# A change to a kernel

A Trainium2 kernel in raw Bass. Each change is traced through the code before it is run; then its result is given, and at the end why.

## The inputs

From the reference program:

~~~python
kernel_name = 'mk_conv_attn_hybrid_d2_conv_nhwc768_r2_c5be90'
~~~

The reference program's inputs, by name, type and shape:

~~~text
x: float32 [4, 32, 32, 384]
L0_conv_in_proj_w: float32 [384, 384]
L0_conv_conv_w: float32 [192, 1, 3, 3]
L0_conv_conv_b: float32 [192]
L0_conv_x_proj_w: float32 [4, 56, 192]
L0_conv_dt_projs_w: float32 [4, 192, 24]
L0_conv_dt_projs_b: float32 [4, 192]
L0_conv_A_logs: float32 [768, 16]
L0_conv_Ds: float32 [768]
L0_conv_out_norm_g: float32 [192]
L0_conv_out_norm_b: float32 [192]
L0_conv_out_proj_w: float32 [384, 192]
L1_attn_w_qkv: float32 [384, 1152]
L1_attn_b_qkv: float32 [1152]
L1_attn_w_proj: float32 [384, 384]
L1_attn_b_proj: float32 [384]
L1_ffn_router_w: float32 [384, 8]
L1_ffn_w1: float32 [8, 384, 1536]
L1_ffn_b1: float32 [8, 1536]
L1_ffn_w2: float32 [8, 1536, 384]
L1_ffn_b2: float32 [8, 384]
~~~

## The kernel

This version passes the check below. Parts that the changes do not touch are left out, as marked.

~~~python
from contextlib import ExitStack
import concourse.bass as bass
from concourse import mybir
ALU = mybir.AluOpType
ACT = mybir.ActivationFunctionType
AX = mybir.AxisListType
F32 = mybir.dt.float32
BF16 = mybir.dt.bfloat16
U32 = mybir.dt.uint32
B, HW, C, DI, N, R, K = 4, 32, 384, 192, 16, 24, 4
S = HW * HW
T = B * S
P = 128
CT = C // P
H2 = P // 2
J = DI // H2
NP = B // 2
NQ = NP * 2 * J
OJ = 2 * J
PART = 3
DR = 2 * R
SR = 2 * N
BR = PART * SR
UN = 2 * N
HALF = S // 2
DELTA_AT = (8, 9, 11, 12)
POOL_AT = 12
# ... lines 28 to 34 stand in the diff
TB = S // P
NH = 12
HD = C // NH
# ... lines 38 to 40 left out
CPT = CAP // P
# ... lines 42 to 44 left out
CW = C + 2
TURN_AT = 1
class Count:
    def __init__(self, eng, sem):
        self.eng, self.sem, self.base, self.n, self.loop, self.per = eng, sem, 0, 0, None, 0
    def enter(self, i, per):
        self.base, self.n, self.loop, self.per = self.base + self.n, 0, i, per
# ... lines 52 to 54 left out
    def step(self, ins):
        ins.then_inc(self.sem, 1)
        self.n += 1
        v = self.base + self.n
# ... lines 59 to 64 stand in the diff
    def take(self, *dims, dtype=F32, rows=P):
        n = 1
        for d in dims:
            n *= d
        cols = n // 2 if dtype == BF16 else n
        assert self.at + cols <= self.end, (self.at, cols, self.end)
        v = self.arena[0:rows, self.at:self.at + cols]
        self.at += cols
        if dtype != F32:
            v = v.bitcast(dtype)
        if len(dims) > 1:
            names = [f"d{i}" for i in range(len(dims))]
            v = v.rearrange(f"p ({' '.join(names)}) -> p {' '.join(names)}", **dict(zip(names[1:], dims[1:])))
        return v
def hybrid_block_kernel(nc, a, out):
# ... lines 80 to 85 stand in the diff
        COLS = 53200
# ... lines 87 to 93 stand in the diff
        a_neg = always.take(OJ, 2, N)
        dt_bias = always.take(OJ, 2, 1)
        d_sum = always.take(OJ, 1)
        d_two = always.take(2, OJ)
        conv_b, norm_g, norm_b = always.take(J), always.take(J), always.take(J)
        b1_col, bq_col = always.take(E, MT), always.take(CT)
        sel_lhs = always.take(N, P, dtype=BF16)
# ... lines 101 to 107 stand in the diff
        w_in, conv_w = ra.take(CT, 2, J, P), ra.take(J, TAPS)
        gn_sel, gn_back = ra.take(CT, GRP), ra.take(CT, P)
        bst, mv, chan = ra.take(2, CT, 2, 6), ra.take(2, CT, 2), ra.take(2, CT, 2)
        gst, gaff, caff = ra.take(2, 4), ra.take(2, 2), ra.take(2, CT, 2)
        rw = Region(arena, BCD, COLS - CPT * CW)
        z_sb, xpad, conv_diag = rw.take(J, S), rw.take(J, PADW, PADW), rw.take(J, PE_TAPS, P)
        tap_sum = rw.take(2, S)
# ... lines 115 to 125 stand in the diff
        r4 = Region(arena, R4, COLS - CPT * CW)
        w_out, mean_w = r4.take(J, C), r4.take(P)
        z4, yt, ysq, yg, rst4 = r4.take(J, HALF), r4.take(J, HALF), r4.take(J, HALF), r4.take(J, HALF), r4.take(HALF)
        x2 = Region(arena, XY - NT * CW, XY).take(NT, CW)
        r5 = Region(arena, R4 + CT * M, COLS)
        xn5, xnT = r5.take(2, C + 1), r5.take(CT, S)
# ... lines 132 to 146 left out
        tstat, trstd, tbst, tmv = rg.take(NT, 2), rg.take(NT, 1), rg.take(4, 6), rg.take(4, 2)
# ... lines 148 to 157 left out
        to_row, from_row = r6.take(2, CPT, dtype=U32), r6.take(2, CPT, dtype=U32)
        g_slot = r6.take(2, CPT)
        ps = ctx.enter_context(nc.psum_tensor("ps", [P, 8, 512], F32))
        def pair_of_banks(b):
            return ps[:, b:b + 2, :].rearrange("p b c -> p (b c)")
# ... lines 163 to 168 stand in the diff
        pool_set, dve_c, act_c = sem("pool_set"), sem("dve_chain"), sem("act_chain")
        a_cut, a_exp, setup = sem("a_clamped"), sem("a_exp"), sem("dve_setup")
        chan_ok, grp_ok, gaff_ok, caff_ok, xn_ok = (sem(n) for n in ("channel_stats", "group_sums", "group_affine", "channel_affine", "xn_ready"))
# ... lines 172 to 178 stand in the diff
        b_ok, c_ok, c_free, dec_ok = (sem(n) for n in ("b_spread", "c_spread", "c_copied", "decay_ready"))
        p1_ok, sc_ok, p2_ok, ya_ok, yev_ok = (sem(n) for n in ("input_ready", "scanned", "readout_ready", "y_added", "y_evacuated"))
        ld4, ld_t, ld_z, yt_ok, mean_ok, yc_ok, sq_ok, var_ok, yn_ok, af_ok, yg_ok, op_ok, ta_ok = (sem(n) for n in (
            "ld_w4", "ld_tokens", "ld_z", "yt_ready", "mean_filled", "centred", "squared", "var_filled", "normed",
            "affine_done", "gated", "outproj_filled", "tokens_added"))
        ld5, xn5_ok, tp_ok, tpc_ok, gr_ok, gc_ok, xk_ok, xkc_ok, vk_ok, bd_ok, m_ok, mc_ok, we_ok, wec_ok, bro_ok = (sem(n) for n in (
            "ld_w5", "tokens_normed", "turned", "turned_copied", "gram_added", "gram_copied", "xk_filled", "xk_copied", "vk_added", "vk_masked",
            "m_filled", "m_copied", "weff_filled", "weff_copied", "bias_row"))
        at_ok, ta2_ok, x2_ok, t2_ok, t2c_ok, lg_ok, lgc_ok = (sem(n) for n in (
            "attn_filled", "attn_added", "x2_ready", "x2_turned", "x2_turned_copied", "logits_filled", "logits_copied"))
        x2s_ok = sem("x2_stored")
        passed = sem("passed")
        gvar_ok, gstd_ok, std_ok = sem("group_var"), sem("group_std"), sem("std_ready")
        tvar_ok, tstd_ok = sem("token_var"), sem("token_std")
        shift_ok, rexp_ok, hot_ok, cum_ok, idx_ok = (sem(n) for n in ("logits_shifted", "router_exp", "one_hot", "cumsum_filled", "slots_ready"))
        zero_st, scat, ld_w, ld_xe, ld_b2 = sem("zeros_stored"), sem("scattered"), [sem("ld_set0"), sem("ld_set1")], sem("ld_slots"), sem("ld_b2")
        xt_ok, xtc_ok, h_ok, hg_ok, o_ok, ob_ok, og_ok, yo_st = (sem(n) for n in (
            "slots_turned", "slots_turned_copied", "h_filled", "h_gelu", "o_filled", "o_biased", "o_gelu", "rows_scattered"))
        meta_ok, res_ld, fin_ok = sem("slot_owner"), sem("residuals_in"), sem("final_ready")
        tok_st, out_st = sem("tokens_kept"), sem("tokens_out")
        CONSTS = [
            (ident, "ident"), (ones, "ones"), (a_neg, "a_logs"), (dt_bias, "dt_bias"), (d_two, "ds"),
# ... lines 201 to 205 left out
        PLACED = 16 * 2 * PART
        block = ctx.enter_context(nc.Block())
        def settled(eng):
# ... lines 209 to 215 stand in the diff
            for dst, name in CONSTS:
                sp.dma_start(dst, a[name]).then_inc(ld_c, 16)
            sp.wait_ge(pool_set, 4)
            for e in range(E):
                sp.dma_start(slot_in[e * CAP:(e + 1) * CAP].rearrange("(p i) c -> p (i c)", i=CPT), blank.rearrange("p i c -> p (i c)")).then_inc(zero_st, 16)
            def store_z(p):
                for r in range(2):
                    sp.wait_ge(ev_free, 3 + p * 9 + (3 * r + 3))
                    lo = H2 * (1 - r)
                    sp.dma_start(z_dram[p, H2 * r:H2 * r + H2], z_sb[lo:lo + H2]).then_inc(z_st[r], 16)
            with nc.sync.Fori(0, NP - 1) as p:
                store_z(p)
                sp.wait_ge(ip_ok, 1 + p * 9 + 6)
# ... lines 229 to 242 stand in the diff
                sp.wait_ge(z_st[r], 1 + 16 * NP)
            sp.dma_start(w_out, a["w_out"]).then_inc(ld4, 16)
            sp.dma_start(mean_w, a["mean_w"]).then_inc(ld4, 16)
            sp.dma_start(z4, z_dram[0, :, :, 0:HALF]).then_inc(ld_z, 16)
            sp.dma_start(tok, a["x_tok"]).then_inc(ld_t, 16)
            sp.wait_ge(zero_st, 16 * E)
            for dst, name in ((w_kv, "w_kv"), (w_qT, "w_qT"), (w_p, "w_p"), (bkv, "b_kv"), (head_mask, "head_mask"),
                              (rt_w, "router_w"), (bproj[0:1], "b_proj"), (rank8, "rank"), (tri, "tri")):
                sp.dma_start(dst, a[name]).then_inc(ld5, 16)
# ... lines 252 to 258 stand in the diff
            out_v, tok_v = out.rearrange("(i p) c -> p i c", p=P), tok_dram.rearrange("(i p) c -> p i c", p=P)
            for b in range(B):
                sp.wait_ge(ta2_ok, 1 + b * TB + TB)
                rows_b = tok[:, b * TB:(b + 1) * TB]
# ... lines 263 to 266 left out
            sp.wait_ge(scat, 16 * NT)
            slot_in_v = slot_in.rearrange("(e i p) c -> e p i c", i=CPT, p=P)
            sp.dma_start(xe, slot_in_v[0]).then_inc(ld_xe, 16)
            sp.dma_start(b2_bc, a["b2"].rearrange("e c -> (e c)").partition_broadcast(P)).then_inc(ld_b2, 16)
# ... lines 271 to 285 left out
            sp.wait_ge(yo_st, 16 * NT)
        @block.gpsimd
        def _(pool):
# ... lines 289 to 292 left out
            nc.gpsimd.iota(token, [[P, NT]], base=0, channel_multiplier=1).then_inc(token_ok, 1)
            pool.sem_inc(p2_ok, RING)
            pool.sem_inc(x2s_ok, 2)
            with nc.gpsimd.Fori(0, NP) as p:
                for j in range(J):
                    pool.wait_ge(ev_free, 3 + p * 9 + (6 + j + 1))
                    nc.gpsimd.tensor_copy(xy[:, p * OJ + (J + j), :].rearrange("p (w h) -> p w h", h=HW),
                                          xy[:, p * OJ + j, :].rearrange("p (h w) -> p w h", w=HW)).then_inc(xT_ok, 1)
# ... lines 301 to 317 stand in the diff
            with nc.gpsimd.Fori(0, B) as b:
                for i in range(TB):
# ... lines 320 to 323 left out
            pool.wait_ge(x2s_ok, 2 + NT)
            for i in range(NT):
                pool.indirect_dma_start(out=slot_in, out_offset=bass.IndirectOffsetOnAxis(ap=slot_s[:, i:i + 1], axis=0),
# ... lines 327 to 348 left out
        def _(act):
            chain = Count(act, act_c)
            act.sem_inc(ev_free, 3)
            act.sem_inc(dts_ok, 2)
            act.sem_inc(c_free, 1)
            act.sem_inc(tpc_ok, 2)
            for s in (t2c_ok, lgc_ok, og_ok):
                act.sem_inc(s, 1)
            act.wait_ge(ld_c, LD_C)
            act.wait_ge(a_cut, 1)
            nc.scalar.activation(a_neg, a_neg, ACT.Exp).then_inc(a_exp, 1)
            act.wait_ge(pool_set, 4)
            with nc.scalar.Fori(0, NP) as p:
                for r in range(2):
                    act.wait_ge(gvar_ok, p * 2 + (r + 1))
                    nc.scalar.activation(gaff[0:GRP, r, 0:1], gst[0:GRP, r, 3:4], ACT.Sqrt, bias=eps_col[0:GRP]).then_inc(gstd_ok, 1)
                    act.wait_ge(z_st[r], 1 + p * 16)
                    for j in range(J):
                        n = 3 * r + j
                        lo, zlo = H2 * r, H2 * (1 - r)
                        act.wait_ge(ip_ok, 1 + p * 9 + (n + 1))
                        nc.scalar.activation(xpad[lo:lo + H2, j, 1:1 + HW, 1:1 + HW],
                                             SLOT3[n % 3][lo:lo + H2].rearrange("p (h w) -> p h w", w=HW),
                                             ACT.Copy).then_inc(xh_ok, 1)
                        nc.scalar.activation(z_sb[zlo:zlo + H2, j], SLOT3[n % 3][zlo:zlo + H2], ACT.Silu).then_inc(ev_free, 1)
                for j in range(J):
                    act.wait_ge(conv_ok, p * J + (2 + j + 1))
                    settled(act)
                    nc.scalar.activation(xy[:, p * OJ + j, :], SLOT3[j], ACT.Silu, bias=conv_b[:, j:j + 1]).then_inc(ev_free, 1)
            def delta_weights(q, dr):
                nc.scalar.activation(wdt_cur[0:DR, dr], dt_w[0:DR, q % OJ, dr, :], ACT.Copy).then_inc(wdt_ok, 1)
            delta_weights(0, 0)
            with nc.scalar.Fori(0, NP) as p:
                for k in range(K):
# ... lines 383 to 388 stand in the diff
                    nc.scalar.activation(parts[H2:P, k % 2, 1], rest[H2:P, k % 2], ACT.Copy).then_inc(mid_ok, 1)
            u_made = [None]
            def delta_parts(q, dr, step):
                jq = q * 2 + dr
                bias = dt_bias[:, q % OJ, dr, :]
                if step == 0:
# ... lines 395 to 397 left out
                    settled(act)
                    nc.scalar.activation(dlt[:, dr], C_PS, ACT.Identity, bias=bias).then_inc(dtev_ok, 1)
# ... lines 400 to 402 left out
                elif step == 2:
                    act.wait_ge(act_c, u_made[0])
                    nc.scalar.activation(dux[:, dr], t_abs, ACT.Exp, scale=-1.0).then_inc(u_ok, 1)
# ... lines 406 to 408 left out
            def units(q, first, last):
                for u in range(UN):
                    dr, n = divmod(u, N)
# ... lines 412 to 421 stand in the diff
                    act.wait_ge(c_ok, U + 1)
                    act.wait_ge(p2_ok, U + 1)
                    nc.scalar.activation(c_sb[:, u % RING], C_PS, ACT.Copy).then_inc(c_free, 1)
                    if not (last and dr):
# ... lines 426 to 430 left out
            for r in range(2):
                act.wait_ge(z_st[r], 1 + 16 * NP)
# ... lines 433 to 440 stand in the diff
            with nc.scalar.Fori(1, NQ - 1) as q:
                chain.enter(q - 1, PER)
                units(q, False, False)
            chain.leave(NQ - 2)
            units(NQ - 1, False, True)
            with nc.scalar.Fori(0, 2 * NP) as c:
# ... lines 447 to 457 left out
            nc.scalar.activation(trstd.rearrange("p i s -> p (i s)"), tstat[:, :, 1], ACT.Sqrt, bias=eps_col).then_inc(tstd_ok, 1)
            def turned(b, i):
                act.wait_ge(tp_ok, b * TB + (2 + i + 1))
                act.wait_ge(at_ok, 1 + b * TB)
                nc.scalar.activation(xnT[:, :, i * P:(i + 1) * P],
                                     ps[:, i % 2, 0:C].rearrange("p (t c) -> p t c", t=CT), ACT.Copy).then_inc(tpc_ok, 1)
            def x2_turned(b, i, bank):
                act.wait_ge(t2_ok, b * TB + (i + 2))
                act.wait_ge(lg_ok, b * TB + (i + 1))
                nc.scalar.activation(x2T[:, i % 2], ps[:, bank, 0:C].rearrange("p (t c) -> p t c", t=CT),
                                     ACT.Copy).then_inc(t2c_ok, 1)
            def logits_out(b):
                act.wait_ge(lg_ok, b * TB + (2 + TB))
                settled(act)
                nc.scalar.activation(logit[:, bass.ts(b, TB), :], ps[:, 7, C:C + TB * E].rearrange("p (i e) -> p i e", e=E),
                                     ACT.Copy).then_inc(lgc_ok, 1)
            def image(b, first):
# ... lines 475 to 483 left out
                for t in range(CT):
                    act.wait_ge(m_ok, b * CT + (t + 1))
                    ins = nc.scalar.activation(m_sb[:, t], ps[:, 2 + t, 0:C], ACT.Copy)
                ins.then_inc(mc_ok, 1)
                for cb, bank in enumerate((5, 0, 1)):
                    act.wait_ge(we_ok, b * (CT + 1) + (cb + 2))
                    ins = nc.scalar.activation(w_eff[:, cb], ps[:, bank, 0:C], ACT.Copy)
# ... lines 491 to 502 left out
            nc.scalar.activation(logit, logit, ACT.Exp).then_inc(rexp_ok, 1)
            act.wait_ge(idx_ok, 1)
            def slots_turned(e, s):
                for t in range(CT):
                    act.wait_ge(xt_ok, e * CT + (t + 1))
                    nc.scalar.activation(xeT[:, s, t], ps[:, t, :], ACT.Copy).then_inc(xtc_ok, 1)
            def expert(e, s, first, last):
# ... lines 510 to 518 left out
                for i in range(CPT):
                    act.wait_ge(ob_ok, 1 + e * CPT + (i + 1))
                    nc.scalar.activation(yo[:, i], y_pre[:, i % 2], ACT.Gelu_apprx_tanh).then_inc(og_ok, 1)
                    if i == TURN_AT and not last:
# ... lines 523 to 526 left out
            with nc.scalar.Fori(1, E // 2 - 1) as g:
                for s in range(2):
                    expert(g * 2 + s, s, False, False)
            expert(E - 2, 0, False, False)
# ... lines 531 to 537 stand in the diff
            for s in (ip_ok, var_ok, at_ok, op_ok):
                pe.sem_inc(s, 1)
            pe.wait_ge(ld_c, LD_C)
            pe.wait_ge(setup, 1)
            with nc.tensor.Fori(0, NP) as p:
# ... lines 543 to 571 left out
            pe.wait_ge(ev_free, 3 + 9 * NP)
            pe.wait_ge(xT_ok, J * NP)
            with nc.tensor.Fori(0, NP) as p:
                for k in range(K):
                    o = k % 2
                    pe.wait_ge(split_ok, p * (2 * K) + (2 * k + 1))
                    pe.wait_ge(dts_ok, p * K + (k + 1))
                    for h in range(2):
                        for j in range(J):
                            mm = pe.matmul(SLOT3[k % 2][:, h * 512:(h + 1) * 512], xproj_w[:, k, j],
                                           xy[:, p * OJ + (o * J + j), h * 512:(h + 1) * 512],
                                           start=(j == 0), stop=(j == J - 1))
                    mm.then_inc(xp_ok, 1)
            def spread(q, u, m, dst):
# ... lines 586 to 592 stand in the diff
                for h in range(2):
                    mm = pe.matmul(C_PS[:, h * 512:(h + 1) * 512], wdt_cur[0:DR, dr],
                                   dts[0:DR, q // J, dr, h * 512:(h + 1) * 512], start=True, stop=True)
                mm.then_inc(dt_ok, 1)
            def add_y(q, u):
                if u == 0 and not (isinstance(q, int) and q == 0):
# ... lines 599 to 605 stand in the diff
                if u >= LAG:
                    add_y(q, u - LAG)
# ... lines 608 to 618 stand in the diff
                        pe.wait_ge(dtev_ok, q * 2 + (dr + 2))
                    pe.wait_ge(c_free, U + 1)
                    spread(q, u, 1, C_PS).then_inc(c_ok, 1)
                    if not after_dt:
                        add_trailing_y(q, u, first)
                    if n == DT_AT and not (last and dr):
                        pe.wait_ge(c_free, U + 2)
                        delta_product(q + dr, 1 - dr)
            pe.wait_ge(dts_ok, 2 + 1)
# ... lines 628 to 635 stand in the diff
                tile_steps(q, False, False)
            tile_steps(NQ - 1, False, True)
            for u in range(UN - LAG, UN):
                add_y(NQ - 1, u)
# ... lines 640 to 645 left out
            def square_sums(c):
                pe.wait_ge(sq_ok, c * J + J)
# ... lines 648 to 678 stand in the diff
                for t in range(CT):
                    mm = pe.transpose(ps[:, i % 2, t * P:(t + 1) * P], xn5[:, i % 2, t * P:(t + 1) * P], ident)
# ... lines 681 to 794 left out
            with nc.tensor.Fori(0, E // 2 - 1) as g:
# ... lines 796 to 800 left out
        def _(dve):
            chain = Count(dve, dve_c)
# ... lines 803 to 809 stand in the diff
            nc.vector.tensor_scalar(a_neg, a_neg, A_LOG_MAX, None, ALU.min).then_inc(a_cut, 1)
            for j in range(J):
                for tap in range(PE_TAPS):
                    nc.vector.tensor_scalar(conv_diag[:, j, tap], ident, conv_w[:, j, tap:tap + 1], None, ALU.mult)
            nc.vector.tensor_tensor(d_sum.rearrange("p q one -> p (q one)"), d_two[:, 0], d_two[:, 1], ALU.add).then_inc(setup, 1)
            dve.wait_ge(a_exp, 1)
            nc.vector.tensor_scalar(a_neg, a_neg, -1.0, None, ALU.mult).then_inc(setup, 1)
            with nc.vector.Fori(0, NP) as p:
                chain.enter(p, 2 * 8 + J * (TAPS - PE_TAPS))
                for r in range(2):
                    dve.wait_ge(ld_x[r], p * 16 + 16)
                    for t in range(CT):
                        for h in range(2):
                            ins = nc.vector.bn_stats(bst[:, r, t, h], xt[:, r, t, h * 512:(h + 1) * 512])
                    chain.link(ins)
                    settled(dve)
                    for t in range(CT):
                        ins = nc.vector.bn_aggr(mv[:, r, t], bst[:, r, t].rearrange("p h s -> p (h s)"))
# ... lines 828 to 838 left out
                    nc.vector.scalar_tensor_tensor(out=gaff[0:GRP, r, 1:2], in0=g[:, 0:1], scalar=-1.0,
                                                   in1=gaff[0:GRP, r, 0:1], op0=ALU.mult, op1=ALU.mult).then_inc(gaff_ok, 1)
                    dve.wait_ge(caff_ok, p * 2 + (r + 1))
                    chain.link(nc.vector.tensor_copy(caff[:, r], ps[:, 7, 0:2 * CT].rearrange("p (t s) -> p t s", s=2)))
                    for t in range(CT):
                        ins = nc.vector.tensor_scalar(xt[:, r, t], xt[:, r, t], caff[:, r, t, 0:1], caff[:, r, t, 1:2], ALU.mult, ALU.add)
                    ins.then_inc(xn_ok, 1)
                for j in range(J):
# ... lines 847 to 858 left out
                    nc.vector.tensor_tensor(SLOT3[j], SLOT3[j], tap_sum[:, j % 2], ALU.add).then_inc(conv_ok, 1)
            chain.leave(NP)
            with nc.vector.Fori(0, NP) as p:
                for k in range(K):
                    dve.wait_ge(split_ok, p * (2 * K) + (2 * k + 2))
                    dve.wait_ge(hi_ok, p * K + (k + 1))
                    nc.vector.tensor_tensor(rest[H2:P, k % 2], SLOT3[k % 2][H2:P], parts[H2:P, k % 2, 0],
                                            ALU.subtract).then_inc(split_ok, 1)
                    dve.wait_ge(mid_ok, p * K + (k + 1))
                    nc.vector.tensor_tensor(parts[H2:P, k % 2, 2], rest[H2:P, k % 2], parts[H2:P, k % 2, 1],
                                            ALU.subtract).then_inc(split_ok, 1)
            def delta(q, dr, step):
                jq = q * 2 + dr
                if step == 0:
                    dve.wait_ge(u_ok, jq + 1)
                    nc.vector.tensor_scalar(t_w, dux[:, dr], 1.0, None, ALU.add).then_inc(w_ok, 1)
                elif step == 1:
                    dve.wait_ge(w_ok, jq + 1)
                    nc.vector.scalar_tensor_tensor(out=t_abs, in0=t_w, scalar=-1.0, in1=dux[:, dr],
                                                   op0=ALU.add, op1=ALU.subtract).then_inc(lost_ok, 1)
                elif step == 2:
                    dve.wait_ge(ln_ok, jq + 1)
                    nc.vector.scalar_tensor_tensor(out=dlt[:, dr], in0=dlt[:, dr], scalar=0.0, in1=t_w,
                                                   op0=ALU.max, op1=ALU.add).then_inc(pd_ok, 1)
                elif step == 3:
# ... lines 884 to 890 stand in the diff
            def scans(q, first, last):
                for u in range(UN):
                    dr, n = divmod(u, N)
                    U = q * UN + u
                    if n == 0:
# ... lines 896 to 907 stand in the diff
                    if n in DELTA_AT and not (last and dr):
                        delta(q + dr, 1 - dr, DELTA_AT.index(n))
# ... lines 910 to 912 left out
            with nc.vector.Fori(1, NQ - 1) as q:
                scans(q, False, False)
            scans(NQ - 1, False, True)
            evacuate_y(NQ - 1)
            dve.wait_ge(yev_ok, NQ)
            def add_orders(c):
                p, h = c // 2, c % 2
                dve.wait_ge(yg_ok, 1 + c * J)
                for j in range(J):
                    nc.vector.tensor_tensor(yt[:, j].rearrange("p (h w) -> p h w", w=HW),
                                            xy[:, p * OJ + j, :].rearrange("p (h w) -> p h w", w=HW)[:, bass.ts(h, HW // 2), :],
                                            xy[:, p * OJ + (J + j), :].rearrange("p (w h) -> p h w", h=HW)[:, bass.ts(h, HW // 2), :],
                                            ALU.add).then_inc(yt_ok, 1)
# ... lines 926 to 929 left out
            def scale_down(c):
                dve.wait_ge(std_ok, c + 1)
                chain.link(nc.vector.reciprocal(rst4, rst4))
                for j in range(J):
                    nc.vector.tensor_tensor(yt[:, j], yt[:, j], rst4, ALU.mult).then_inc(yn_ok, 1)
            def gate_y(c):
                dve.wait_ge(ld_z, c * 16 + 16)
                dve.wait_ge(op_ok, 1 + c * 8)
# ... lines 938 to 979 stand in the diff
            dve.sem_inc(tvar_ok, 1)
            dve.wait_ge(tstd_ok, 1)
            chain.link(nc.vector.reciprocal(trstd, trstd))
            dve.wait_ge(ld5, 16 * 9)
            def attend(b, g):
                for i in range(4 * g, 4 * g + 4):
                    dve.wait_ge(at_ok, 1 + b * TB + (i + 1))
                    row = tok[:, b * TB + i, :]
                    nc.vector.tensor_tensor(row, row, ps[:, 3 + i % 2, 0:C], ALU.add).then_inc(ta2_ok, 1)
            def stats(b, g):
                dve.wait_ge(ta2_ok, 1 + b * TB + (4 * g + 4))
                settled(dve)
                for i in range(4 * g, 4 * g + 4):
                    ins = nc.vector.bn_stats(bst5[:, i], tok[:, b * TB + i, :])
                chain.link(ins)
                settled(dve)
                for i in range(4 * g, 4 * g + 4):
                    ins = nc.vector.bn_aggr(mv5[:, i], bst5[:, i])
                ins.then_inc(tvar_ok, 1)
            def normalise(b, g):
# ... lines 1000 to 1003 left out
                for i in range(4 * g, 4 * g + 4):
                    nc.vector.tensor_scalar(x2_cur[:, i], tok[:, b * TB + i, :], mv5[:, i, 0:1], rstd5[:, i],
                                            ALU.subtract, ALU.mult).then_inc(x2_ok, 1)
            chain.link(nc.vector.memset(xn5[:, :, C:C + 1], 1.0))
            def token_norm(b, i):
                dve.wait_ge(gr_ok, b * TB + (i + 1))
                nc.vector.tensor_scalar(xn5[:, i % 2, 0:C], tok[:, b * TB + i, :], tstat[:, b * TB + i, 0:1],
                                        trstd[:, b * TB + i, :], ALU.subtract, ALU.mult).then_inc(xn5_ok, 1)
            def image(b, last):
# ... lines 1013 to 1017 left out
                for t, bank in enumerate((5, 0, 1)):
                    dve.wait_ge(xk_ok, b * (CT + 1) + (t + 2))
                    ins = nc.vector.scalar_tensor_tensor(out=xk[:, t], in0=bkv[:, 0], scalar=gram[:, t, C:C + 1],
# ... lines 1021 to 1055 left out
            for e in range(E):
                ins = nc.vector.tensor_tensor_scan(run[:, :, e], ones[:, 0:NT], tot[:, :, e], 0.0, ALU.mult, ALU.add)
# ... lines 1058 to 1098 left out
def _layouts(i):
# ... lines 1100 to 1115 left out
    for im in range(2):
# ... lines 1117 to 1123 left out
    for im in range(2):
# ... lines 1125 to 1131 left out
    rows = lambda v: v.reshape((CT, P) + v.shape[1:]).swapaxes(0, 1)
# ... lines 1133 to 1141 left out
    row = np.arange(BR)
# ... lines 1143 to 1171 left out
~~~

## The check

Each version is built for the chip and then run in the instruction-level simulator with its race detector on. The run must end, and the outputs must be finite and agree with the reference within bounds. A version can fail by a data race, a semaphore race, a deadlock, NaN or inf, wrong values, a read of memory that it has not written, or a refusal by the build. The simulator fills memory that was never written with NaN and refuses most reads of bytes that still belong to an earlier tile.

## Change 1, to the kernel above

~~~diff
--- before.py
+++ after.py
@@ -28,7 +28,11 @@
 DT_AT = 4
 ACT_AT = (5, 6, 7, 10)
 RING = 4
-LAG = 3
+HRING = 8
+LAG = 4
+ON_POOL = (2, 5, 8, 11, 14)
+LEAD = 3
+AHEAD = 4
 PADW = HW + 2
 TAPS, PE_TAPS = 9, 5
 NT = T // P
@@ -59,6 +63,12 @@
         return v if self.loop is None else self.loop * self.per + v
     def link(self, ins):
         self.eng.wait_ge(self.sem, self.step(ins))
+def pool_units(u):
+    return u // N * len(ON_POOL) + sum(n in ON_POOL for n in range(u % N))
+POOL_UNITS = [u for u in range(UN) if u % N in ON_POOL]
+VEC_UNITS = UN - len(POOL_UNITS)
+def fed(slot, before=UN):
+    return sum(u % HRING == slot for u in POOL_UNITS if u < before)
 class Region:
     def __init__(self, arena, start, end):
         self.arena, self.at, self.end = arena, start, end
@@ -80,6 +90,8 @@
     with ExitStack() as ctx:
         def sem(name):
             return ctx.enter_context(nc.semaphore(name))
+        bc_dram = nc.dram_tensor("bc_parts", (2 * NP, BR, 2, 2, S), BF16, kind="Internal").ap()
+        b_dram = nc.dram_tensor("b_rows", (2 * NP, 2, SR, S), F32, kind="Internal").ap()
         z_dram = nc.dram_tensor("z_scratch", (NP, P, J, S), F32, kind="Internal").ap()
         slot_in = nc.dram_tensor("slot_in", (E * CAP, CW), F32, kind="Internal").ap()
         tok_dram = nc.dram_tensor("tokens", (T, C), F32, kind="Internal").ap()
@@ -87,7 +99,7 @@
         arena = ctx.enter_context(nc.sbuf_tensor("arena", [P, COLS], F32))
         ALWAYS = 3700
         XY = ALWAYS + NQ * S
-        BCD = XY + 16 * S
+        BCD = XY + 12 * S
         always = Region(arena, 0, ALWAYS)
         ident, ones = always.take(P), always.take(P)
         eps_col = always.take(1)
@@ -101,7 +113,7 @@
         dt_w = always.take(OJ, 2, P)
         xy = Region(arena, ALWAYS, XY).take(NQ, S)
         rb = Region(arena, XY, BCD)
-        bc = rb.take(2 * NP, 2, 2, S, dtype=BF16)
+        bc = rb.take(2, 2, 2, S, dtype=BF16)
         dts = rb.take(2 * NP, 2, S)
         ra = Region(arena, XY, BCD)
         xt = ra.take(2, CT, S)
@@ -115,11 +127,12 @@
         xproj_w = rw.take(K, J, P)
         parts = rw.take(2, PART, S, dtype=BF16)
         rest = rw.take(2, S)
+        rows = rw.take(2, S)
         blank = Region(arena, COLS - CPT * CW, COLS).take(CPT, CW)
         rs = Region(arena, BCD, COLS - CPT * CW)
         t_abs, t_w = rs.take(S), rs.take(S)
         dlt, dux, decay = rs.take(2, S), rs.take(2, S), rs.take(RING, S)
-        hst, c_sb = rs.take(RING, S), rs.take(RING, S)
+        hst, c_sb = rs.take(HRING, S), rs.take(RING, S)
         wdt_cur = rs.take(2, P)
         tok = Region(arena, XY, BCD).take(NT, C)
         R4 = XY + NT * C
@@ -163,6 +176,9 @@
         SLOT3 = [pair_of_banks(b) for b in (0, 2, 4)]
         B_PS = [pair_of_banks(0), pair_of_banks(2)]
         C_PS, Y_PS = pair_of_banks(4), pair_of_banks(6)
+        OP_PAIR, OP_BACK, OP_SEEN = (2, 4, 6, 4), (8, 4, 8, 4), 8
+        def op_bank(i, r):
+            return OP_PAIR[i] + r
         TAIL_T2 = (0, 1)
         ld_c, ld_x, z_st = sem("ld_consts"), [sem("ld_x0"), sem("ld_x1")], [sem("z_stored0"), sem("z_stored1")]
         token_ok = sem("token_numbers")
@@ -172,7 +188,9 @@
         ip_ok, ev_free, xh_ok, xT_ok = sem("slot_filled"), sem("slot_free"), sem("xh_padded"), sem("x_by_columns")
         xp_ok, hi_ok, mid_ok, split_ok, dts_ok = (sem(n) for n in ("xproj_filled", "split_hi", "split_mid", "split_steps", "dt_rows_copied"))
         conv_ok = sem("taps_added")
-        bc_st = [sem("bc_placed0"), sem("bc_placed1")]
+        bc_st, bc_ld = [sem("bc_stored0"), sem("bc_stored1")], sem("bc_loaded")
+        rows_ok, rows_st, in_ok = sem("rows_copied"), [sem("rows_stored0"), sem("rows_stored1")], sem("input_on_pool")
+        b_ld = [sem(f"b_row{i}") for i in range(HRING)]
         wdt_ok, dt_ok, dtev_ok, lost_ok, ln_ok = (sem(n) for n in ("dt_weights", "dt_filled", "dt_evacuated", "lost_part", "ln_ready"))
         d_ok, du_ok, pd_ok = sem("delta_ready"), sem("delta_x_ready"), sem("delta_uncorrected")
         u_ok, w_ok = sem("u_ready"), sem("w_ready")
@@ -209,7 +227,7 @@
             eng.sem_inc(passed, 1)
         @block.sync
         def _(sp):
-            for s in (*z_st, *bc_st):
+            for s in (*z_st, *bc_st, *rows_st):
                 sp.sem_inc(s, 1)
             for r in range(2):
                 sp.dma_start(xt[:, r], a["xT"][r]).then_inc(ld_x[r], 16)
@@ -229,14 +247,39 @@
                 for r in range(2):
                     sp.dma_start(xt[:, r], a["xT"][p * 2 + (2 + r)]).then_inc(ld_x[r], 16)
             store_z(NP - 1)
-            with nc.sync.Fori(0, NP) as p:
+            def load_bc(po):
+                sp.dma_start(bc[0:BR, po % 2], bc_dram[po]).then_inc(bc_ld, 16)
+            for p in range(NP):
                 for k in range(K):
                     o, dr = k % 2, k // 2
                     sp.wait_ge(split_ok, p * (2 * K) + (4 + 2 * k + 2))
                     for part in range(PART):
                         for m in range(2):
-                            sp.dma_start(bc[part * SR:part * SR + SR, p * 2 + o, dr, m, :],
+                            sp.dma_start(bc_dram[p * 2 + o, part * SR:part * SR + SR, dr, m],
                                          parts[H2 + m * SR:H2 + m * SR + SR, k % 2, part]).then_inc(bc_st[k % 2], 16)
+                    sp.wait_ge(rows_ok, p * K + (k + 1))
+                    sp.dma_start(b_dram[p * 2 + o, dr], rows[H2:H2 + SR, k % 2]).then_inc(rows_st[k % 2], 16)
+                if p == 0:
+                    for o in range(2):
+                        sp.wait_ge(bc_st[o], 1 + K // 2 * PLACED)
+                    load_bc(0)
+                    load_bc(1)
+            def b_row(q, u):
+                dr, n = divmod(u, N)
+                sp.wait_ge(ya_ok, q * UN + u + 1)
+                for im in range(2):
+                    sp.dma_start(hst[H2 * im:H2 * im + H2, u % HRING],
+                                 b_dram[q // J, dr, im * N + n].partition_broadcast(H2)).then_inc(b_ld[u % HRING], 16)
+            for k in range(2):
+                sp.wait_ge(z_st[k], 1 + 16 * NP)
+                sp.wait_ge(bc_st[k], 1 + K * NP // 2 * PLACED)
+                sp.wait_ge(rows_st[k], 1 + K * NP // 2 * 16)
+            for U in range(NQ * UN):
+                if U % UN in POOL_UNITS:
+                    b_row(U // UN, U % UN)
+                if U % (J * UN) == 0 and J * UN <= U < 3 * J * UN:
+                    sp.wait_ge(c_ok, U)
+                    load_bc(U // (J * UN) + 1)
             sp.wait_ge(yev_ok, NQ)
             sp.wait_ge(du_ok, 2 * NQ)
             for r in range(2):
@@ -252,7 +295,7 @@
             with nc.sync.Fori(1, 2 * NP) as c:
                 sp.wait_ge(yg_ok, 1 + c * J)
                 sp.dma_start(z4, z_dram[c // 2, :, :, bass.ts(c % 2, HALF)]).then_inc(ld_z, 16)
-            sp.wait_ge(ta_ok, 4 + NT)
+            sp.wait_ge(ta_ok, OP_SEEN + NT)
             w1_v = a["w1"].rearrange("e (t p) m -> e p t m", p=P)
             w2_v = a["w2"].rearrange("e (t p) c -> e p t c", p=P)
             sp.dma_start(w1[0], w1_v[0]).then_inc(ld_w[0], 16)
@@ -301,17 +344,30 @@
             def delta_x(q, dr):
                 pool.wait_ge(d_ok, q * 2 + (dr + 1))
                 nc.gpsimd.tensor_tensor(dux[:, dr], dlt[:, dr], xy[:, q, :], ALU.mult).then_inc(du_ok, 1)
+            def make_input(q, u):
+                dr, slot = u // N, u % HRING
+                pool.wait_ge(du_ok, q * 2 + (dr + 1))
+                pool.wait_ge(b_ld[slot], q * (32 * fed(slot)) + 32 * (fed(slot, u) + 1))
+                nc.gpsimd.tensor_tensor(hst[:, slot], hst[:, slot], dux[:, dr], ALU.mult).then_inc(in_ok, 1)
             def read_outs(q, last):
                 for u in range(UN):
                     dr, n = divmod(u, N)
                     U = q * UN + u
+                    if u + LEAD < UN:
+                        if u + LEAD in POOL_UNITS:
+                            make_input(q, u + LEAD)
+                    elif not last and u + LEAD - UN in POOL_UNITS:
+                        make_input(q + 1, u + LEAD - UN)
                     pool.wait_ge(sc_ok, U + 3)
                     pool.wait_ge(c_free, U + 2)
-                    nc.gpsimd.tensor_tensor(hst[:, u % RING], hst[:, u % RING], c_sb[:, u % RING], ALU.mult).then_inc(p2_ok, 1)
+                    nc.gpsimd.tensor_tensor(hst[:, u % HRING], hst[:, u % HRING], c_sb[:, u % RING], ALU.mult).then_inc(p2_ok, 1)
                     if n == POOL_AT and not (last and dr):
                         delta_x(q + dr, 1 - dr)
             pool.wait_ge(xT_ok, NP * J)
             delta_x(0, 0)
+            for u in range(LEAD):
+                if u in POOL_UNITS:
+                    make_input(0, u)
             with nc.gpsimd.Fori(0, NQ - 1) as q:
                 read_outs(q, False)
             read_outs(NQ - 1, True)
@@ -383,6 +439,8 @@
                     o, dr = k % 2, k // 2
                     act.wait_ge(xp_ok, p * K + (k + 1))
                     act.wait_ge(bc_st[k % 2], p * (K * PLACED // 2) + (1 + k // 2 * PLACED))
+                    act.wait_ge(rows_st[k % 2], p * (K * 16 // 2) + (1 + k // 2 * 16))
+                    nc.scalar.activation(rows[H2:H2 + SR, k % 2], SLOT3[k % 2][H2:H2 + SR], ACT.Copy).then_inc(rows_ok, 1)
                     nc.scalar.activation(parts[H2:P, k % 2, 0], SLOT3[k % 2][H2:P], ACT.Copy).then_inc(hi_ok, 1)
                     nc.scalar.activation(dts[0:DR, p * 2 + o, dr, :], SLOT3[k % 2][0:DR], ACT.Copy).then_inc(dts_ok, 1)
                     act.wait_ge(split_ok, p * (2 * K) + (4 + 2 * k + 1))
@@ -412,10 +470,12 @@
                     U = q * UN + u
                     if n == 0:
                         act.wait_ge(d_ok, q * 2 + (dr + 1))
-                    if not (first and u < RING):
-                        act.wait_ge(sc_ok, U + (3 - RING))
+                    kept = 2 if n in ON_POOL else RING
+                    dst = B_PS[u % 2] if n in ON_POOL else decay[:, u % RING]
+                    if not (first and u < kept):
+                        act.wait_ge(sc_ok, U + (3 - kept))
                         settled(act)
-                    nc.scalar.activation(decay[:, u % RING], dlt[:, dr], ACT.Exp,
+                    nc.scalar.activation(dst, dlt[:, dr], ACT.Exp,
                                          scale=a_neg[:, q % OJ, dr, n:n + 1]).then_inc(dec_ok, 1)
                     if n == ACT_AT[0] and not (last and dr):
                         delta_parts(q + dr, 1 - dr, 0)
@@ -433,8 +493,9 @@
             for step in range(len(ACT_AT)):
                 delta_parts(0, 0, step)
             act.wait_ge(split_ok, 4 + 2 * K * NP)
-            for b in bc_st:
-                act.wait_ge(b, 1 + K * NP // 2 * PLACED)
+            for k in range(2):
+                act.wait_ge(bc_st[k], 1 + K * NP // 2 * PLACED)
+                act.wait_ge(rows_st[k], 1 + K * NP // 2 * 16)
             act.wait_ge(setup, 2)
             units(0, True, False)
             PER = 2
@@ -531,7 +592,7 @@
             expert(E - 1, 1, False, True)
         @block.tensor
         def _(pe):
-            pe.sem_inc(ya_ok, RING)
+            pe.sem_inc(ya_ok, HRING)
             for s in (tp_ok, gr_ok, lg_ok, o_ok):
                 pe.sem_inc(s, 2)
             pe.sem_inc(t2_ok, 1)
@@ -586,7 +647,7 @@
                 dr, n = divmod(u, N)
                 for h in range(2):
                     mm = pe.matmul(dst[:, h * 512:(h + 1) * 512], sel_lhs[0:BR, n],
-                                   bc[0:BR, q // J, dr, m, h * 512:(h + 1) * 512], start=True, stop=True)
+                                   bc[0:BR, q % OJ // J, dr, m, h * 512:(h + 1) * 512], start=True, stop=True)
                 return mm
             def delta_product(q, dr):
                 pe.wait_ge(wdt_ok, q * 2 + (dr + 1))
@@ -599,7 +660,7 @@
                     pe.wait_ge(yev_ok, q)
                 pe.wait_ge(p2_ok, q * UN + (u + 1 + RING))
                 for h in range(2):
-                    mm = pe.matmul(Y_PS[:, h * 512:(h + 1) * 512], ident, hst[:, u % RING, h * 512:(h + 1) * 512],
+                    mm = pe.matmul(Y_PS[:, h * 512:(h + 1) * 512], ident, hst[:, u % HRING, h * 512:(h + 1) * 512],
                                    start=(u == 0), stop=(u == UN - 1))
                 mm.then_inc(ya_ok, 1)
             def add_trailing_y(q, u, first):
@@ -608,11 +669,14 @@
                 elif not first:
                     add_y(q - 1, UN - LAG + u)
             def tile_steps(q, first, last):
+                if not first and not last:
+                    pe.wait_ge(bc_ld, 16 * (q // J + 1))
                 for u in range(UN):
                     dr, n = divmod(u, N)
                     U = q * UN + u
-                    pe.wait_ge(sc_ok, U + 1)
-                    spread(q, u, 0, B_PS[u % 2]).then_inc(b_ok, 1)
+                    if n not in ON_POOL:
+                        pe.wait_ge(sc_ok, U + 1)
+                        spread(q, u, 0, B_PS[u % 2]).then_inc(b_ok, 1)
                     after_dt = n == DT_AT + 1 and not (last and dr)
                     if after_dt:
                         add_trailing_y(q, u, first)
@@ -628,8 +692,7 @@
             delta_product(0, 0)
             pe.wait_ge(split_ok, 4 + 2 * K * NP)
             pe.wait_ge(dts_ok, 2 + K * NP)
-            for b in bc_st:
-                pe.wait_ge(b, 1 + K * NP // 2 * PLACED)
+            pe.wait_ge(bc_ld, 16 * 2)
             pe.wait_ge(dtev_ok, 1)
             tile_steps(0, True, False)
             with nc.tensor.Fori(1, NQ - 1) as q:
@@ -648,31 +711,34 @@
                 for j in range(J):
                     mm = pe.matmul(ps[:, 1, :], mean_w, ysq[:, j], start=(j == 0), stop=(j == J - 1))
                 mm.then_inc(var_ok, 1)
-            def out_proj(c, r, tiles):
-                lo = H2 * r
-                pe.wait_ge(yg_ok, 1 + c * J + J)
-                for i in tiles:
-                    pe.wait_ge(ta_ok, c * 8 + (4 * r + i + 1))
-                    for j in range(J):
-                        mm = pe.matmul(ps[:, 2 + i, 0:C], yg[lo:lo + H2, j, i * P:(i + 1) * P], w_out[lo:lo + H2, j],
+            def out_proj(c, i):
+                if i == 0:
+                    pe.wait_ge(yg_ok, 1 + c * J + J)
+                for r in range(2):
+                    pe.wait_ge(ta_ok, c * 8 + (OP_SEEN + 2 * i + r + 1 - OP_BACK[i]))
+                for j in range(J):
+                    for r in range(2):
+                        lo, hi = H2 * r, H2 * r + H2
+                        mm = pe.matmul(ps[:, op_bank(i, r), 0:C], yg[lo:hi, j, i * P:(i + 1) * P], w_out[lo:hi, j],
                                        start=(j == 0), stop=(j == J - 1))
-                    mm.then_inc(op_ok, 1)
+                        if j == J - 1:
+                            mm.then_inc(op_ok, 1)
             def gated_steps(c, last):
-                out_proj(c, 0, range(2))
+                out_proj(c, 0)
+                out_proj(c, 1)
                 if not last:
                     mean_sums(c + 1)
-                out_proj(c, 0, range(2, 4))
-                out_proj(c, 1, range(1))
+                out_proj(c, 2)
                 if not last:
                     square_sums(c + 1)
-                out_proj(c, 1, range(1, 4))
+                out_proj(c, 3)
             mean_sums(0)
             square_sums(0)
             with nc.tensor.Fori(0, 2 * NP - 1) as c:
                 gated_steps(c, False)
             gated_steps(2 * NP - 1, True)
             pe.wait_ge(ld5, 16 * 9)
-            pe.wait_ge(ta_ok, 4 + NT)
+            pe.wait_ge(ta_ok, OP_SEEN + NT)
             def turn(b, i):
                 pe.wait_ge(xn5_ok, b * TB + (i + 1))
                 pe.wait_ge(tpc_ok, b * TB + (i + 1))
@@ -803,7 +869,7 @@
             dve.sem_inc(split_ok, 4)
             dve.sem_inc(conv_ok, 2)
             dve.sem_inc(sc_ok, 2)
-            dve.sem_inc(ta_ok, 4)
+            dve.sem_inc(ta_ok, OP_SEEN)
             for s in (yg_ok, ta2_ok, bd_ok, ob_ok):
                 dve.sem_inc(s, 1)
             dve.wait_ge(ld_c, LD_C)
@@ -884,7 +950,7 @@
                     dve.wait_ge(pd_ok, jq + 1)
                     nc.vector.tensor_tensor(dlt[:, dr], dlt[:, dr], t_abs, ALU.subtract).then_inc(d_ok, 1)
             def evacuate_y(q):
-                dve.wait_ge(ya_ok, q * UN + (UN + RING))
+                dve.wait_ge(ya_ok, q * UN + (UN + HRING))
                 dve.wait_ge(du_ok, q * 2 + 2)
                 nc.vector.scalar_tensor_tensor(out=xy[:, q, :], in0=xy[:, q, :], scalar=d_sum[:, q % OJ, :], in1=Y_PS,
                                                op0=ALU.mult, op1=ALU.add).then_inc(yev_ok, 1)
@@ -896,12 +962,19 @@
                         dve.wait_ge(du_ok, q * 2 + (dr + 1))
                     if u == LAG and not first:
                         evacuate_y(q - 1)
-                    dve.wait_ge(b_ok, U + 1)
-                    nc.vector.tensor_tensor(B_PS[u % 2], B_PS[u % 2], dux[:, dr], ALU.mult).then_inc(p1_ok, 1)
-                    dve.wait_ge(p1_ok, U + 1)
-                    dve.wait_ge(dec_ok, U + 1)
-                    dve.wait_ge(ya_ok, U + 1)
-                    h, f, x = hst[:, u % RING], decay[:, u % RING], B_PS[u % 2]
+                    h, slot = hst[:, u % HRING], B_PS[u % 2]
+                    if n in ON_POOL:
+                        f, x = slot, h
+                        dve.wait_ge(in_ok, q * len(POOL_UNITS) + (pool_units(u) + 1))
+                        dve.wait_ge(dec_ok, U + 1)
+                    else:
+                        f, x = decay[:, u % RING], slot
+                        seen = q * VEC_UNITS + (u - pool_units(u) + 1)
+                        dve.wait_ge(b_ok, seen)
+                        nc.vector.tensor_tensor(x, x, dux[:, dr], ALU.mult).then_inc(p1_ok, 1)
+                        dve.wait_ge(p1_ok, seen)
+                        dve.wait_ge(dec_ok, U + 1)
+                        dve.wait_ge(ya_ok, U + 1)
                     if dr:
                         h, f, x = h[:, ::-1], f[:, ::-1], x[:, ::-1]
                     nc.vector.tensor_tensor_scan(h, f, x, 0.0, ALU.mult, ALU.add).then_inc(sc_ok, 1)
@@ -938,42 +1011,46 @@
                 for j in range(J):
                     dve.wait_ge(af_ok, c * J + (j + 1))
                     nc.vector.tensor_tensor(yg[:, j], yt[:, j], z4[:, j], ALU.mult).then_inc(yg_ok, 1)
-            def add_tokens(c, r, tiles):
-                first = (c // 2) * (2 * TB) + (c % 2) * 4 + r * TB
+            def add_tokens(c, tiles):
+                first = (c // 2) * (2 * TB) + (c % 2) * 4
+                lo, n = min(tiles), len(tiles)
                 for i in tiles:
-                    dve.wait_ge(op_ok, 1 + c * 8 + (4 * r + i + 1))
-                    row = tok[:, first + i, :]
-                    nc.vector.tensor_tensor(row, row, ps[:, 2 + i, 0:C], ALU.add).then_inc(ta_ok, 1)
-                dve.wait_ge(ta_ok, c * 8 + (4 + 4 * r + max(tiles) + 1))
+                    for r in range(2):
+                        dve.wait_ge(op_ok, 1 + c * 8 + (2 * i + r + 1))
+                        row = tok[:, first + r * TB + i, :]
+                        nc.vector.tensor_tensor(row, row, ps[:, op_bank(i, r), 0:C], ALU.add).then_inc(ta_ok, 1)
+                dve.wait_ge(ta_ok, c * 8 + (OP_SEEN + 2 * (lo + n)))
                 settled(dve)
                 for i in tiles:
-                    ins = nc.vector.bn_stats(tbst[:, i], tok[:, first + i, :])
+                    for r in range(2):
+                        ins = nc.vector.bn_stats(tbst[:, r * n + i - lo], tok[:, first + r * TB + i, :])
                 chain.link(ins)
                 settled(dve)
-                for i in tiles:
-                    ins = nc.vector.bn_aggr(tmv[:, i], tbst[:, i])
+                for k in range(2 * n):
+                    ins = nc.vector.bn_aggr(tmv[:, k], tbst[:, k])
                 chain.link(ins)
-                lo, hi = min(tiles), max(tiles) + 1
-                chain.link(nc.vector.tensor_copy(tstat[:, bass.ds(first + lo, hi - lo), :], tmv[:, lo:hi]))
+                settled(dve)
+                for r in range(2):
+                    ins = nc.vector.tensor_copy(tstat[:, bass.ds(first + r * TB + lo, n), :], tmv[:, r * n:r * n + n])
+                chain.link(ins)
             def gated_steps(c, last):
                 if not last:
                     add_orders(c + 1)
-                add_tokens(c, 0, range(2))
+                add_tokens(c, range(2))
                 if not last:
                     centre(c + 1)
-                add_tokens(c, 0, range(2, 4))
-                add_tokens(c, 1, range(1))
+                add_tokens(c, range(2, 3))
                 if not last:
                     scale_down(c + 1)
                     gate_y(c + 1)
-                add_tokens(c, 1, range(1, 4))
+                add_tokens(c, range(3, 4))
             add_orders(0)
             centre(0)
             scale_down(0)
             gate_y(0)
             dve.wait_ge(ld_t, 16)
             with nc.vector.Fori(0, 2 * NP - 1) as c:
-                chain.enter(c, 13)
+                chain.enter(c, 10)
                 gated_steps(c, False)
             chain.leave(2 * NP - 1)
             gated_steps(2 * NP - 1, True)
~~~

### Trace

1. Hunks in order.
 - Constants: `HRING = 8`, `LAG` 3→4, `ON_POOL`, `LEAD = 3`, unused `AHEAD`.
 - Helpers `pool_units`, `POOL_UNITS`, `fed`; DRAM scratch `bc_dram`, `b_dram`.
 - Arena: `BCD` at XY+12·S, `bc` with two slots, new `rows`, `hst` with 8 slots.
 - `OP_PAIR/OP_BACK/OP_SEEN`; semaphores `bc_ld`, `rows_ok`, `rows_st`, `in_ok`, `b_ld[8]`.
 - SP: parts and `rows` go to DRAM, `load_bc` and `b_row` bring them back; `ta_ok` waits move to `OP_SEEN`.
 - Pool: `make_input`. ACT: `rows` copy; decay into `B_PS` for pool units.
 - PE: `ya_ok` seed 8, `bc_ld` waits, B spread skipped for pool units, `out_proj` over pairs of banks 2 to 7.
 - DVE: two scan forms, `add_tokens` over both images, chain count 13→10.

2. Sizes. S=1024, J=3, NP=2, NQ=12, UN=32, NT=32. `bc` is 4096 fp32 columns and `dts` 8192, together 12·S exactly; `tok` is 32·384=12288, also exact. `BCD` falls by 4096 and `hst` grows by 4096, so the region `rs` still ends where it did: 28276+22784=51060. `rw` is 19212 columns with `rows`, less than `rs`. No new space is needed.

3. Does the moved `dts` (columns 4096 to 12288 of `rb`) hit live `xt` or `w_in`? ACT writes it after `xp_ok`, and PE starts that phase only after `pe.wait_ge(ev_free, 3 + 9 * NP)`, the end of in-projection and convolution. `load_bc(0)` comes later still, after `bc_st`. The old bytes are dead.

4. `hst` spans offsets 10240 to 18432 from `BCD`, over `xproj_w`, `parts`, `rest` and part of `rows`. SP's first `b_row(0,2)` follows waits on all `z_st`, `bc_st` and `rows_st`, and on `split_ok` up to 20. ACT waits on the same stores before `units(0, ...)`, so DVE's first scan inherits that order through `dec_ok`. `c_sb[0]` lies over `rows[1]`, covered by ACT's `rows_st` wait. `wdt_cur` at 22528 is beyond `rw`.

5. `rows` and the PSUM it reads: the ACT copy comes ahead of `hi_ok`, and ScalarE is strict FIFO. PE refills the slot only after `split_ok` for k-2, behind that `hi_ok`. Reuse of `rows[k%2]`: thresholds 1, 17, 33, 49; the next store on the same semaphore follows ACT's wait through `rows_ok`. Ordered.

6. Ring of 8. Unit U needs unit U-8 added: `ya_ok` seeded 8, wait U+1, exact. For pool units SP carries it: `sp.wait_ge(ya_ok, q * UN + u + 1)`. The pool units are 2,5,8,11,14,18,21,24,27,30, slots 2,5,0,3,6 twice; `fed(slot)` is 2, thresholds 64q+32 and 64q+64. Two DMAs share one `b_ld`, but the full 32 is awaited, and the next pair on that slot is issued only after pool, scan, read-out and `ya_ok`. No mixed count there.

7. `B_PS` as decay target. ACT at u=2 waits `sc_ok` 3, the seed 2 plus scan 0, so bank pair 0/1 is free; PE at u=4 waits 5, scan 2 done. The scan takes f from PSUM and x from SBUF in place, so only one input is PSUM. VectorE and ScalarE may access PSUM in 4-byte dtypes. `seen` counts the 22 vector units per q and `in_ok` the 10 pool units; `b_ok` and `p1_ok` increment only for vector units. Agreement.

8. Can `dux` be overwritten under `make_input`? ACT rewrites `dux[:,1]` at u=7 after scan 3 of this q; DVE has by then waited `in_ok` for unit 30 of q-1. Closed by `dve.wait_ge(in_ok, ...)`. For `make_input(q+1,2)` at pool u=31, `delta_x(q+1,0)` was issued at u=28.

9. Deadlock? Pool at U=95 waits for the row of 98, which SP issues after `c_ok` 96. C spread 95 needs C copy 94, hence read-out 90, already past. PE's trailing add at step 95 comes after that spread. With LAG 4, PE at u=3 adds unit 31 of q-1, DVE evacuates at u=4, then PE's u=0 add proceeds. No cycle.

10. `bc_ld` is one semaphore for two slots. Issues: `load_bc(0)` and `load_bc(1)` together; `load_bc(2)` at U=96 after `sp.wait_ge(c_ok, U)`; `load_bc(3)` at U=192 after `c_ok` 192. PE: first `pe.wait_ge(bc_ld, 16 * 2)`, both loads, sound. In the loop `16 * (q // J + 1)`: q=1,2 need 16, q=3..5 need 32, already seen; q=6 needs 48; q=9 needs 64.

11. Is load 2 known complete before load 3 is issued? SP never waits on `bc_ld`. `c_ok` 192 shows only that PE finished q=5, and in q=3..5 PE waited for 32, which loads 0 and 1 supply. The first wait that needs load 2 is PE's 48 at q=6, and SP may issue load 3 as soon as spread 191 finishes, just before that wait. Thus 32 plus some engines of load 2 plus some of load 3 can make 48 while part of `bc[:,0]` has not landed. The Trainium skill's page on DMA says completion is not FIFO per issuing engine and describes two in-flight DMAs sharing one semaphore as this fault. The SP queue therefore does not order them; the long time between issues is not an order.

12. Does anything else order them? The `b_row` DMAs have other semaphores, and `ya_ok` follows units whose data came from `bc[:,1]`. Nothing links to load 2's completion. The wait at q=6 can be met by different increments.

13. Out-projection. Banks by i: 2/3, 4/5, 6/7, 4/5. i=1 waits for the earlier i=3 (real count 8c-1+r), i=3 for this c's i=1 (8c+3+r); i=0 and 2 look back a whole c. Each row tile has its own bank, so the interleaved groups never share one. `op_ok` order 2i+r+1 matches `add_tokens`. Chain count: three calls with three links, plus the reciprocal, is 10. `gate_y(c+1)` waits for `out_proj(c,3)`, whose i=1 adds precede it: no deadlock.

14. Weighing: the ring, aliasing, PSUM and counts close. The open place is `bc_ld` at q=6, where loads 2 and 3 increment unordered and 48 is an intermediate value. A happens-before detector should report a semaphore race; the values in a timed run would probably be right, since load 2 lands early, so a pass remains possible if the detector takes one queue's DMAs as ordered.

Verdict before the run: it fails with a semaphore race (chance of passing: 36 in 100).

### Result

The version passed the check. It also gave the right result on a Trainium2 chip.

## Why change 1 passed

A near version failed with a data race:

~~~text
PsumBankConflict: PSUM bank conflict (core 0): DVE READ(ps) and the earlier Activation READ(ps) both use PSUM bank 0, partitions 64-95, and nothing orders them: the earlier instruction is Activation instruction #38 and engine DVE is only synchronized with Activation instructions through #37.
Prior Instruction I-1713 : ACT Activation wait:S[rows_stored0]>=R[Activation_tmp_1710] out=[dt.float32@arena_set+3450240:[[53200, 32], [1, 1024]]] in=[dt.float32@ps_set+262144:[[4096, 32], [1, 1024]], 0, 1, 0] func=ActivationFunctionType.Copy  update:S[rows_copied]++1
[cut]
~~~

From that version to this one:

~~~diff
--- before.py
+++ after.py
@@ -440,7 +440,7 @@
                     act.wait_ge(xp_ok, p * K + (k + 1))
                     act.wait_ge(bc_st[k % 2], p * (K * PLACED // 2) + (1 + k // 2 * PLACED))
-                    nc.scalar.activation(parts[H2:P, k % 2, 0], SLOT3[k % 2][H2:P], ACT.Copy).then_inc(hi_ok, 1)
                     act.wait_ge(rows_st[k % 2], p * (K * 16 // 2) + (1 + k // 2 * 16))
                     nc.scalar.activation(rows[H2:H2 + SR, k % 2], SLOT3[k % 2][H2:H2 + SR], ACT.Copy).then_inc(rows_ok, 1)
+                    nc.scalar.activation(parts[H2:P, k % 2, 0], SLOT3[k % 2][H2:P], ACT.Copy).then_inc(hi_ok, 1)
                     nc.scalar.activation(dts[0:DR, p * 2 + o, dr, :], SLOT3[k % 2][0:DR], ACT.Copy).then_inc(dts_ok, 1)
                     act.wait_ge(split_ok, p * (2 * K) + (4 + 2 * k + 1))
~~~

The likeliest break is the added ScalarE copy of PSUM into `rows`. It reads `SLOT3[k % 2][H2:H2 + SR]`, partitions 64 to 95. VectorE, once `hi_ok` arrives, reads `SLOT3[k % 2][H2:P]` for `rest`. No two engines may touch one PSUM bank and quadrant together, reads against reads included: the Trainium skill's PSUM page states this, and the checker enforces it.

The passing version issues the `rows` copy before the `parts` copy that carries `.then_inc(hi_ok, 1)`. ScalarE is strict FIFO, so `dve.wait_ge(hi_ok, p * K + (k + 1))` covers both reads. The later `dts` copy reads only `[0:DR]`, partitions 0 to 47, which are other quadrants.

The near version put the `rows` copy after the `hi_ok` increment. Its message names bank 0, partitions 64-95, Activation instruction #38 (I-1713, which updates `rows_copied`), with DVE synchronized only through #37, likely the `parts` copy. The DVE instruction is not printed; likely it is the subtraction into `rest`. Moving that one line is the whole difference between the two versions.

The trace in hindsight. Steps 11 and 12 went wrong, and step 14, which rests on them, with its "loads 2 and 3 increment unordered": "Nothing links to load 2's completion." The later `b_row` DMAs were dismissed for having other semaphores. SP issues row 98 after `load_bc(2)`. At U=190, `sp.wait_ge(ya_ok, q * UN + u + 1)` needs 191, so units through 182 are added, 98 among them, and its `b_ld` wait was met.

The Trainium skill's DMA page makes each increment a strongly ordered write, landing after every earlier write from that SDMA engine. By its rule for k, `b_row`'s 64 partitions give 16 engines, as do load 2's 96. So load 2 has likely landed, and `bc_ld` stands at 48, before `load_bc(3)` issues. How the detector orders this is not printed; the adverse schedule was not run.

Step 5 used the copy's place before `hi_ok` only for PE's refill and never asked about VectorE's concurrent read. Step 4 omits that `hst` also covers the last 268 columns of `tap_sum` (10240 to 10508), which is dead by then.

To carry over. When a change adds a ScalarE read of a PSUM bank and quadrant that VectorE also reads, check that it is issued no later than the instruction whose increment releases VectorE, or that it waits for VectorE's read. Before calling a shared DMA semaphore racy, check whether a later DMA on the same queue and the same engines was already awaited.
